# A change to a kernel

A Trainium2 kernel in raw Bass. Each change is traced through the code before it is run; then its result is given, and at the end why.

## The inputs

From the reference program:

~~~python
kernel_name = 'mk_gnn_resnorm_d4_gnn_r64_ef5f40'
~~~

The reference program's inputs, by name, type and shape:

~~~text
x: float32 [50000, 256]
src: int32 [12500]
dst: int32 [12500]
edge_attr_8: float32 [12500, 8]
edge_weight: float32 [12500]
L0_gnn_eps: float32 [1]
L0_gnn_W1: float32 [256, 256]
L0_gnn_b1: float32 [256]
L0_gnn_g1: float32 [256]
L0_gnn_be1: float32 [256]
L0_gnn_W2: float32 [256, 256]
L0_gnn_b2: float32 [256]
L0_gnn_g2: float32 [256]
L0_gnn_be2: float32 [256]
L1_gnn_W: float32 [4, 256, 64]
L1_gnn_a: float32 [4, 1, 128]
L2_gnn_Wq: float32 [256, 256]
L2_gnn_Wk: float32 [256, 256]
L2_gnn_Wv: float32 [256, 256]
L2_gnn_Wo: float32 [256, 256]
L3_gnn_W: float32 [256, 256]
L3_gnn_att_src: float32 [4, 64]
L3_gnn_att_dst: float32 [4, 64]
L3_gnn_bias: float32 [256]
~~~

## The kernel

This version passes the check below. Parts that the changes do not touch are left out, as marked.

~~~python
from contextlib import ExitStack
import concourse.bass as bass
import concourse.mybir as mybir
import numpy as np
F32 = mybir.dt.float32
I32 = mybir.dt.int32
BF16 = mybir.dt.bfloat16
F32R = mybir.dt.float32r
ALU = mybir.AluOpType
ACT = mybir.ActivationFunctionType
X = mybir.AxisListType.X
N, F, E = 50000, 256, 12500
P = 125
T = E // P
CH = 4 * P
NCH = N // CH
KH = F // 128
# ... lines 18 to 42 left out
    def __init__(self, eng, sem, base=0):
        self.eng, self.sem, self.base, self.n = eng, sem, base, 0
# ... lines 45 to 52 left out
def stages(eng, steps, tiles=100, total=None):
# ... lines 54 to 83 left out
    def sb(self, name, shape, dt=F32):
        return self.ctx.enter_context(self.nc.sbuf_tensor(f"{self.name}_{name}", shape, dt))
    def ps(self, name, shape, dt=F32):
        return self.ctx.enter_context(self.nc.psum_tensor(f"{self.name}_{name}", shape, dt))
    def sem(self, name):
        s = self.nc.alloc_semaphore(f"{self.name}_{name}")
        self.sems.append(s)
        return s
# ... lines 92 to 112 left out
def setup(nc, env, d):
    ph = Phase(nc, "setup")
    s_dma, s_g, s_g2, s_v = ph.sem("dma"), ph.sem("masks"), ph.sem("iota"), ph.sem("steps")
# ... lines 116 to 123 left out
    rest, part = ph.sb("rest", [3, F]), ph.sb("part", [3, F], BF16)
    w_gat, w_self = env["w_gat"], env["w_self"]
# ... lines 126 to 187 left out
            ch.step(dve.tensor_scalar(env["bias_all"][:, :], env["bias_all"][:, :], 1.0, None, ALU.add))
            ch.step(dve.memset(env["one3"][:, :], 1.0))
            ch.step(dve.tensor_copy(rest[:, :], env["bias_all"][0:3, :]))
# ... lines 191 to 194 left out
                ch.step(dve.tensor_copy(env["bias3"][:, :], part[:, :]) if n == 0 else
                        dve.tensor_tensor(env["bias3"][:, :], env["bias3"][:, :], part[:, :], ALU.add))
# ... lines 197 to 202 left out
def histogram(nc, env):
    ph = Phase(nc, "hist")
    hot = ph.sb("hot", [P, 2, 2, 2, 256], BF16)
    count = ph.sb("count", [128, 2, 2, 256])
# ... lines 207 to 214 left out
    s_v, s_all, s_tot, s_off, s_one = ph.sem("steps"), ph.sem("counted"), ph.sem("totals"), ph.sem("offsets"), ph.sem("ones")
    base = env["base"]
    with nc.Block() as block:
# ... lines 218 to 249 left out
        def _(pe):
# ... lines 251 to 262 left out
            mm = pe.matmul(acc[:, 1, :], env["ident_bf"][:, :], env["zrow"][:, :], start=False, stop=True,
                           skip_group_check=True)
# ... lines 265 to 276 left out
    ph = Phase(nc, "rank")
# ... lines 278 to 299 left out
        ph.sem(n) for n in ("hot", "keyb", "table", "hotT", "counted", "transposed", "looked", "same_before", "found",
                            "place", "xc", "gram", "seed", "ones"))
# ... lines 302 to 460 left out
def segments(nc, env):
    ph = Phase(nc, "seg")
# ... lines 463 to 469 left out
    s_dma, s_v, s_m, s_t, s_n = ph.sem("loads"), ph.sem("steps"), ph.sem("minus"), ph.sem("rows"), ph.sem("first")
# ... lines 471 to 518 left out
def gin_edges(nc, env, d):
    ph = Phase(nc, "gin")
# ... lines 521 to 526 left out
    cps = ph.ps("carried", [P, 512])
    s_d, s_s, s_sc = ([ph.sem(f"{n}{k}") for k in range(RING)] for n in ("dst_rows", "src_rows", "stored"))
    (s_ix, s_wx, s_msg, s_hs, s_acc, s_lead, s_am, s_row, s_both, s_gr, s_init, s_c) = (
        ph.sem(n) for n in ("index", "write_index", "message", "scaled", "summed", "lead_summed", "emitted", "rows_ready", "both", "gram",
                            "init", "carried"))
    with nc.Block() as block:
# ... lines 533 to 552 left out
        def _(act):
            def index(at):
# ... lines 555 to 639 left out
def rsqrt(act, ch, out, tmp, in_):
    ch.step(act.activation(tmp, in_, ACT.Ln))
    ch.step(act.activation(out, tmp, ACT.Exp, scale=-0.5))
def moments(nc, env):
    ph = Phase(nc, "mom")
# ... lines 645 to 648 left out
    s_v, s_z, s_q, s_a, s_w = ph.sem("steps"), ph.sem("z"), ph.sem("sums"), ph.sem("rsqrt"), ph.sem("var")
# ... lines 650 to 700 left out
    def count(self, per=1, plus=0):
        if isinstance(self.turn, int):
            return per * (self.turn * self.unroll + self.a) + plus
        return self.turn * (per * self.unroll) + (per * self.a + plus)
    def slot(self, ring):
        return self.a % ring
# ... lines 707 to 716 left out
def wait(eng, sem, value):
    if not (isinstance(value, int) and value <= 0):
        eng.wait_ge(sem, value)
RING = 4
def run_stages(eng, steps, total, tiles=100, unroll=RING, behind=4):
    most = max(lag for lag, _ in steps)
    head = unroll * -(-(most + behind) // unroll)
    for t in range(head):
        for lag, step in steps:
            if 0 <= t - lag < total:
                step(At(0, unroll, t - lag))
    with eng.Fori(head // unroll, tiles // unroll) as turn:
        for a in range(unroll):
            for lag, step in steps:
                step(At(turn, unroll, a - lag))
    for t in range(unroll * (tiles // unroll), total + most):
        for lag, step in steps:
            if 0 <= t - lag < total:
                step(At(0, unroll, t - lag))
# ... lines 736 to 744 left out
def row_moments(dve, rows, s_rows, st, s_st, mv, s_mv, q, neg, s_q, s_used, s_hold, counted=2):
# ... lines 746 to 750 left out
    def aggregate(at):
# ... lines 752 to 771 left out
def mlp(nc, env):
    ph = Phase(nc, "mlp")
# ... lines 774 to 782 left out
    tp, y1, y2 = ph.ps("tp", [128, 2, KH, 512]), ph.ps("y1", [128, KH, 512]), ph.ps("y2", [128, KH, 512])
    s_h, s_o = ph.pair("h"), ph.pair("y2_stored")
    s_t, s_hT, s_1, s_r, s_2, s_y, s_st = (ph.sem(n) for n in ("transposed", "hT", "y1", "r", "y2", "y2_copied", "stats"))
    s_v, s_a, s_w = ph.sem("steps"), ph.sem("rsqrt"), ph.sem("var")
    s_hi, s_rp, s_split, s_wp = (ph.sem(n) for n in ("r_rounded", "r_rest", "w_steps", "w_parts"))
    aff = env["affine"]
    pairs = ((0, 0), (0, 1), (1, 0))
    h_v = env["H"].rearrange("(c p j) f -> c p j f", p=P, j=4)
    with nc.Block() as block:
# ... lines 792 to 807 left out
        def _(pe):
            pe.wait_ge(s_wp, 1)
            def product(out, m, w, rows, s):
                terms = [(k, a, b) for k in range(KH) for a, b in pairs]
# ... lines 812 to 861 left out
        def _(pool):
            def rest(at):
                s = at.slot(2)
                for m in range(KH):
                    pool.wait_ge(s_r, at.count(KH, m + 1))
                    pool.wait_ge(s_hi, at.count(KH, m + 1))
                    pool.tensor_tensor(rp[:, s, 1, m, :], r[:, s, m, :], rp[:, s, 0, m, :], ALU.subtract).then_inc(s_rp, 1)
            run_stages(pool, [(0, rest)], NCH, NCH, unroll=2)
        @block.vector
        def _(dve):
# ... lines 872 to 876 left out
            def copies(at):
# ... lines 878 to 880 left out
                for k in range(KH):
                    dve.tensor_copy(hT[:, s, 0, k, :], tp[:, s, k, 0:CH]).then_inc(s_hT, 1)
                dve.wait_ge(s_hT, at.count(2 * KH, KH))
                for k in range(KH):
                    dve.tensor_tensor(hT[:, s, 1, k, :], tp[:, s, k, 0:CH], hT[:, s, 0, k, :], ALU.subtract).then_inc(s_hT, 1)
            def stat(at):
                s = at.slot(2)
                for m in range(KH):
                    dve.wait_ge(s_y, at.count(KH, m + 1))
                    dve.bn_stats(stats[:, m, at.col, :].rearrange("p o n -> p (o n)"), y[:, s, m, :]).then_inc(s_st, 1)
            run_stages(dve, [(3, stat), (0, copies)], NCH, NCH, unroll=2)
            ch = Chain(dve, s_v)
            dve.wait_ge(s_st, KH * NCH)
# ... lines 894 to 901 left out
def nodes(nc, env, d):
    ph = Phase(nc, "nodes")
    J, HC, LONG = 2, CH // 2, 2 * RING
# ... lines 905 to 908 left out
    x3T, ex = ph.sb("x3T", [128, RING, KH, HC]), ph.sb("exp", [P, RING, J, F])
    el, v, out = ph.sb("elu", [P, RING, J, F]), ph.sb("v", [P, RING, J, F]), ph.sb("out", [P, RING, J, F])
# ... lines 911 to 914 left out
    zp, tp, xp = ph.ps("zp", [P, 2, J, F]), ph.ps("tp", [128, 2, KH, 256]), ph.ps("xp", [P, 2, J, F])
    s_y, s_x, o_1, o_2, o_o = (ph.pair(n) for n in ("y_loaded", "x_loaded", "x1_stored", "x2_stored", "out_stored"))
    (s_z, s_zp, s_u, s_q, s_r, s_nm, s_x1, s_x2, s_x3, s_t3, s_c3, s_xp, s_ex, s_el, s_v, s_q2, s_r2, s_out) = (
        ph.sem(n) for n in ("z", "zp", "u", "q", "r", "nm", "x1", "x2", "x3", "x3T", "x3T_copied", "xp", "exp", "elu", "v", "q2", "r2", "out"))
    s_st1, s_st2, s_mv1, s_mv2, c_ra, c_rb, s_hold, s_hold_p = (
        ph.sem(n) for n in ("stats1", "stats2", "mv1", "mv2", "rsqrt_a", "rsqrt_b", "hold", "hold_pool"))
    aff, w_self = env["affine"], env["w_self"]
    x_v, x1_v, x2_v, out_v = (a.rearrange("(c p j) f -> c p j f", p=P, j=4) for a in (d["x"], env["X1"], env["X2"], d["out"]))
    tiles = 2 * NCH
    with nc.Block() as block:
        @block.sync
        def _(sp):
            def load(at):
# ... lines 928 to 931 left out
                wait(sp, s_u, at.count(2, 2 - 4))
# ... lines 933 to 940 left out
            def store(at):
                sp.wait_ge(s_x1, at.count(2 * J, 2 * J))
                put(x1_v, at, x1, o_1)
                sp.wait_ge(s_x2, at.count(2 * J, 2 * J))
                put(x2_v, at, x2, o_2)
            def store_out(at):
                sp.wait_ge(s_out, at.count(2 * J, 2 * J))
# ... lines 948 to 953 left out
        def _(pe):
            def turn_z(at):
                s, b = at.slot(RING), at.slot(2)
                pe.wait_ge(s_z, at.count(2, 2))
                wait(pe, s_u, at.count(1, -1))
# ... lines 959 to 962 left out
            def turn_x3(at):
                s, b = at.slot(RING), at.slot(2)
                pe.wait_ge(s_x3, at.count(J, J))
                wait(pe, s_c3, at.count(1, -1))
                for k in range(KH):
                    for j in range(J):
                        mm = pe.transpose(tp[:, b, k, P * j:P * j + P], x3[:, at.slot(LONG), j, 128 * k:128 * k + 128], env["ident"][0:P, 0:P])
                mm.then_inc(s_t3, 1)
            def product(at):
                s, b = at.slot(RING), at.slot(2)
                pe.wait_ge(s_c3, at.count(1, 1))
                wait(pe, s_el, at.count(1, -1))
                for j in range(J):
                    for k in range(KH):
                        pe.matmul(xp[:, b, j, :], x3T[:, s, k, P * j:P * j + P], w_self[:, k, 0:F], start=(k == 0), stop=False)
                    mm = pe.matmul(xp[:, b, j, :], env["one3"][:, 0:P], env["bias3"][:, :], start=False, stop=True)
                mm.then_inc(s_xp, 1)
            run_stages(pe, [(8, product), (6, turn_x3), (1, turn_z)], tiles, tiles, LONG, LONG)
        @block.scalar
        def _(act):
            def relu(at):
# ... lines 984 to 986 left out
                for m in range(KH):
                    act.activation(z[:, s, m, :], y[:, c, m, HC * h:HC * h + HC], ACT.Relu, bias=aff[:, 3, m:m + 1],
                                   scale=aff[:, 2, m:m + 1]).then_inc(s_z, 1)
            def rsqrt1(at):
                s = at.slot(RING)
                act.wait_ge(s_q, at.count(3, 3))
                wait(act, s_x1, at.count(J, J - J * RING))
                wait(act, s_x2, at.count(J, J - J * RING))
                wait(act, s_nm, at.count(1, 1 - RING))
                ch = Chain(act, c_ra, at.count(2))
                rsqrt(act, ch, r[:, s, :, :], lnq[:, s, :, :], q[:, s, :, :])
                act.sem_inc(s_r, 1)
            def third(at):
                s = at.slot(RING)
                act.wait_ge(s_nm, at.count(1, 1))
                wait(act, s_t3, at.count(1, 1 - LONG))
                wait(act, s_v, at.count(1, 1 - LONG))
                for j in range(J):
                    act.activation(x3[:, at.slot(LONG), j, :], u[:, s, j, :], ACT.Identity, bias=nm[:, s, 2, j:j + 1],
                                   scale=r[:, s, 2, j:j + 1]).then_inc(s_x3, 1)
            def copy_x3(at):
                s, b = at.slot(RING), at.slot(2)
                act.wait_ge(s_t3, at.count(1, 1))
                wait(act, s_xp, at.count(1, 1 - RING))
                act.copy(x3T[:, s, :, :], tp[:, b, :, 0:HC]).then_inc(s_c3, 1)
            def exps(at):
                s, b = at.slot(RING), at.slot(2)
                act.wait_ge(s_xp, at.count(1, 1))
                wait(act, s_el, at.count(1, 1 - RING))
                act.activation(ex[:, s, :, :], xp[:, b, :, :], ACT.Exp, bias=env["minus1"][0:P, :]).then_inc(s_ex, 1)
            def rsqrt2(at):
                s = at.slot(RING)
                act.wait_ge(s_q2, at.count(1, 1))
                wait(act, s_out, at.count(J, J - J * RING))
                ch = Chain(act, c_rb, at.count(2))
                rsqrt(act, ch, r2[:, s, :], lnq2[:, s, :], q2[:, s, :])
# ... lines 1023 to 1025 left out
        def _(dve):
            def add(at):
# ... lines 1028 to 1031 left out
                wait(dve, s_x2, at.count(J, J - J * RING))
                wait(dve, s_x3, at.count(J, J - J * RING))
                dve.tensor_tensor(u[:, s, :, :], zp[:, b, :, :], x[:, s, :, :], ALU.add).then_inc(s_u, 1)
            def stats_of(rows, s_rows, st, s_st, s_mv):
                def stats(at):
                    s = at.slot(RING)
                    dve.wait_ge(s_rows, at.count(1, 1))
                    wait(dve, s_mv, at.count(J, J - J * RING))
                    for j in range(J):
                        dve.bn_stats(st[:, s, j, :], rows[:, s, j, :]).then_inc(s_st, 1)
                return stats
            def moments_of(st, s_st, mv, s_mv, s_used, per=1):
                def aggregate(at):
                    s = at.slot(RING)
                    wait(dve, s_used, at.count(per, per - per * RING))
                    dve.wait_ge(s_st, at.count(J, J))
                    dve.sem_inc(s_hold, 1)
                    for j in range(J):
                        dve.bn_aggr(mv[:, s, j, :], st[:, s, j, :]).then_inc(s_mv, 1)
                return aggregate
            def variances1(at):
# ... lines 1053 to 1055 left out
                for k, (m, a) in enumerate(((1.0, EPS), (1.0 + EPS, EPS * EPS), (1.0 + EPS + EPS * EPS, EPS ** 3))):
                    dve.tensor_scalar(q[:, s, k, :], mv[:, s, :, 1], m, a, ALU.mult, ALU.add).then_inc(s_q, 1)
            def means(at):
# ... lines 1059 to 1061 left out
                wait(dve, s_x2, at.count(J, J - J * RING))
                wait(dve, s_x3, at.count(J, J - J * RING))
                dve.scalar_tensor_tensor(out=nm[:, s, :, :], in0=r[:, s, :, :], scalar=-1.0,
                                         in1=mv[:, s, :, 0].unsqueeze(1).broadcast_to([P, 3, J]), op0=ALU.mult, op1=ALU.mult).then_inc(s_nm, 1)
            def elus(at):
                s, b = at.slot(RING), at.slot(2)
                dve.wait_ge(s_ex, at.count(1, 1))
                wait(dve, s_v, at.count(1, 1 - RING))
                dve.scalar_tensor_tensor(out=el[:, s, :, :].rearrange("p j f -> p (j f)"), in0=ex[:, s, :, :].rearrange("p j f -> p (j f)"),
                                         scalar=1.0, in1=xp[:, b, :, :].rearrange("p j f -> p (j f)"), op0=ALU.min, op1=ALU.max).then_inc(s_el, 1)
# ... lines 1072 to 1076 left out
            def outs(at):
# ... lines 1078 to 1080 left out
                for j in range(J):
                    dve.tensor_scalar(out[:, s, j, :], v[:, s, j, :], mv2[:, s, j, 0:1], r2[:, s, j:j + 1],
                                      ALU.subtract, ALU.mult).then_inc(s_out, 1)
            stats1, stats2 = stats_of(u, s_u, st, s_st1, s_mv1), stats_of(v, s_v, st2, s_st2, s_mv2)
            aggregate1, aggregate2 = moments_of(st, s_st1, mv, s_mv1, s_nm), moments_of(st2, s_st2, mv2, s_mv2, s_out, J)
            run_stages(dve, [(13, outs), (2, add), (11, stats2), (9, elus), (2, stats1), (11, aggregate2), (4, means), (2, aggregate1),
                             (11, variances2), (2, variances1)], tiles, tiles, LONG, LONG)
        @block.gpsimd
        def _(pool):
            def first_two(at):
                s, c = at.slot(RING), at.slot(RING) // 2
                pool.wait_ge(s_nm, at.count(1, 1))
                for k, (dst, done, stored) in enumerate(((x1, s_x1, o_1), (x2, s_x2, o_2))):
# ... lines 1094 to 1098 left out
            def add(at):
                s = at.slot(RING)
                pool.wait_ge(s_el, at.count(1, 1))
                pool.wait_ge(s_x3, at.count(J, J))
                wait(pool, s_out, at.count(J, J - J * RING))
                pool.tensor_tensor(v[:, s, :, :], el[:, s, :, :], x3[:, at.slot(LONG), :, :], ALU.add).then_inc(s_v, 1)
            run_stages(pool, [(10, add), (5, first_two)], tiles, tiles, LONG, LONG)
    ph.end()
def gat_edges(nc, env, d):
    ph = Phase(nc, "gat")
    meta, carry = env["meta"][0], env["meta"][0]["carry"]
    w, ws, w_self = env["w_gat"], env["w_gat_s"], env["w_self"]
# ... lines 1111 to 1114 left out
    xT = ph.sb("xT", [128, RING, 4, P])
    low, hg, msg = ph.sb("low", [P, RING, HW]), ph.sb("hg", [P, RING, HW]), ph.sb("msg", [P, RING, F + H1])
    sc = ph.sb("scores", [P, RING, 4, H1])
    acc, lead = ph.sb("acc", [P, RING, F + H1]), ph.sb("lead", [P, F + H1])
    den, rr = ph.sb("den", [P, RING, H1]), ph.sb("rr", [P, RING, H1])
    hn, g, e1, e2 = (ph.sb(n, [P, RING, F]) for n in ("hn", "g", "e1", "e2"))
    elu, u, x2 = (ph.sb(n, [P, RING, F]) for n in ("elu", "u", "x2"))
# ... lines 1122 to 1128 stand in the diff
    tp3, xp, cps = ph.ps("tp3", [128, 4, 128]), ph.ps("xp", [P, 2, 512]), ph.ps("cps", [P, 512])
    s_d, s_s = [ph.sem(f"dst_rows{k}") for k in range(RING)], [ph.sem(f"src_rows{k}") for k in range(LONG)]
# ... lines 1131 to 1139 stand in the diff
        @block.gpsimd
        def _(pool):
            dram = Rows(ph, pool, N)
            def fetch(at):
                s, l = at.slot(RING), at.slot(LONG)
                wait(pool, s_t, at.count(1, 1 - RING))
                wait(pool, s_u, at.count(1, 1 - LONG))
                if at.is_lead:
                    pool.wait_ge(s_ix, 2 * T + 1)
                    dram.gather(xs[:, l, :], env["X1"], gix[:, l, 1:2], s_s[l])
                    return
                pool.wait_ge(s_ix, at.count(2, 2))
                dram.gather(xd[:, s, :], env["X1"], gix[:, l, 0:1], s_d[s])
                dram.gather(xs[:, l, :], env["X1"], gix[:, l, 1:2], s_s[l])
            def put_x(at):
# ... lines 1155 to 1158 left out
                pool.wait_ge(s_x2, at.count(1, 1))
                dram.scatter(env["X2"], wix[:, l:l + 1], x2[:, s, :], s_w2[s])
                pool.wait_ge(s_x3, at.count(1, 1))
                dram.scatter(env["X3"], wix[:, l:l + 1], x3[:, l, :], s_w3[s])
            def put_out(at):
                s, l = at.slot(RING), at.slot(LONG)
                pool.wait_ge(s_out, at.count(1, 1))
# ... lines 1166 to 1171 left out
        def _(pe):
            def carry_over(at):
                if at.is_lead:
                    pe.wait_ge(s_acc, T)
                    pe.matmul(cps[:, 0:F + H1], carry[:, :], acc[:, (T - 1) % RING, :], start=True, stop=True).then_inc(s_c, 1)
            def turn_rows(at):
# ... lines 1178 to 1182 left out
                wait(pe, s_xT, at.count(1, -1))
                for k in range(KH):
                    pe.transpose(tp[:, b, k, 0:P], xd[:, s, 128 * k:128 * k + 128], env["ident"][0:P, 0:P])
                for k in range(KH):
                    mm = pe.transpose(tp[:, b, 2 + k, 0:P], xs[:, l, 128 * k:128 * k + 128], env["ident"][0:P, 0:P])
                mm.then_inc(s_t, 1)
            def project(at):
# ... lines 1190 to 1192 left out
                pe.wait_ge(s_xT, at.count(1, 1))
                wait(pe, s_hg, at.count(1, -1))
                for k in range(KH):
                    pe.matmul(hp[:, b, 0:F + H1], xT[:, s, k, :], w[:, k, :], start=(k == 0), stop=(k == 1))
                for k in range(KH):
                    mm = pe.matmul(hp[:, b, F + H1:HW], xT[:, s, 2 + k, :], ws[:, k, :], start=(k == 0), stop=(k == 1),
                                   skip_group_check=True)
                mm.then_inc(s_hp, 1)
            def turn_x3(at):
                l = at.slot(LONG)
                pe.wait_ge(s_x3, at.count(1, 1))
                wait(pe, s_x3T, at.count(1, 0))
                for k in range(KH):
                    mm = pe.transpose(tp3[:, k, 0:P], x3[:, l, 128 * k:128 * k + 128], env["ident"][0:P, 0:P])
                mm.then_inc(s_t3, 1)
# ... lines 1208 to 1216 stand in the diff
        def _(act):
            def index(at):
                l = at.slot(LONG)
                wait(act, s_s[l], at.uses(LONG, 16))
                wait(act, s_d[at.slot(RING)], at.uses(RING, 16, -16))
                act.copy(gix[:, l, 1:2], meta["node"][:, at.col]).then_inc(s_ix, 1)
                if not at.is_lead:
                    act.copy(gix[:, l, 0:1], meta["other"][:, at.col]).then_inc(s_ix, 1)
            def copy_rows(at):
# ... lines 1226 to 1228 left out
                act.wait_ge(s_t, at.count(1, 1))
                wait(act, s_hp, at.count(1, 1 - RING))
                act.copy(xT[:, s, :, :], tp[:, b, :, 0:P]).then_inc(s_xT, 1)
            def weights(at):
# ... lines 1233 to 1237 left out
                act.activation(sc[:, s, 2, :], sc[:, s, 1, :], ACT.Exp, scale=-1.0).then_inc(s_e4, 1)
            def exps1(at):
# ... lines 1240 to 1242 left out
                act.activation(e1[:, s, :], g[:, s, :], ACT.Exp).then_inc(s_e1, 1)
            def exps2(at):
# ... lines 1245 to 1247 left out
                act.activation(e2[:, s, :], e1[:, s, :], ACT.Exp, bias=env["minus1"][0:P, :]).then_inc(s_e2, 1)
            def norm2(at):
                s, l = at.slot(RING), at.slot(LONG)
                act.wait_ge(s_q, at.count(3, 3))
                ch = Chain(act, ca, at.count(3))
                rsqrt(act, ch, r[:, s, :], lnq[:, s, :], q[:, s, :])
                ch.step(act.activation(nm[:, s, :], r[:, s, :], ACT.Copy, scale=neg[:, s, :]))
                wait(act, s_w2[s], at.uses(RING, 16))
                act.activation(x2[:, s, :], u[:, s, :], ACT.Identity, bias=nm[:, s, 0:1], scale=r[:, s, 0:1]).then_inc(s_x2, 1)
                wait(act, s_w3[s], at.uses(RING, 16, -16))
                wait(act, s_v, at.count(1, 1 - LONG))
                wait(act, s_t3, at.count(1, 1 - LONG))
                act.activation(x3[:, l, :], u[:, s, :], ACT.Identity, bias=nm[:, s, 1:2], scale=r[:, s, 1:2]).then_inc(s_x3, 1)
            def copy_x3(at):
                s = at.slot(RING)
                act.wait_ge(s_t3, at.count(1, 1))
# ... lines 1264 to 1273 stand in the diff
                             (6 + AHEAD, copy_x3), (5 + AHEAD, norm2), (AHEAD, copy_rows), (11 + AHEAD, norm_out)],
                       T + 1, **stages)
        @block.vector
        def _(dve):
            dve.memset(acc[:, RING - 1, :], 0.0).then_inc(s_init, 1)
            dve.memset(lead[:, :], 0.0).then_inc(s_init, 1)
            dve.wait_ge(s_init, 2)
# ... lines 1281 to 1297 left out
            def scores(at):
# ... lines 1299 to 1310 left out
            def keep_weights(at):
# ... lines 1312 to 1316 left out
            def messages(at):
# ... lines 1318 to 1321 left out
            def add(at):
# ... lines 1323 to 1325 left out
                if at.is_lead:
                    dve.wait_ge(s_lead, T)
                    dve.wait_ge(s_c, 1)
# ... lines 1329 to 1347 left out
            def reciprocals(at):
# ... lines 1349 to 1364 left out
            def elus(at):
                s = at.slot(RING)
                dve.wait_ge(s_e2, at.count(1, 1))
                wait(dve, s_u, at.count(1, 1 - RING))
                dve.scalar_tensor_tensor(out=elu[:, s, :], in0=hn[:, s, :], scalar=0.0, in1=e2[:, s, :],
                                         op0=ALU.max, op1=ALU.add).then_inc(s_elu, 1)
            def residual(at):
# ... lines 1372 to 1374 left out
                wait(dve, s_x3, at.count(1, 1 - RING))
                dve.scalar_tensor_tensor(out=u[:, s, :], in0=elu[:, s, :], scalar=-1.0, in1=xs[:, l, :],
                                         op0=ALU.add, op1=ALU.add).then_inc(s_u, 1)
            stats, aggregate, _ = row_moments(dve, u, s_u, st, s_st, mv, s_mv, q, neg, s_q, s_x3, s_hold, 3)
            def variances(at):
                s = at.slot(RING)
                dve.wait_ge(s_mv, at.count(1, 1))
                wait(dve, s_x3, at.count(1, 1 - RING))
# ... lines 1383 to 1398 stand in the diff
                dve.wait_ge(s_el, at.count(1, 1))
# ... lines 1400 to 1408 stand in the diff
    ph = Phase(nc, name)
    meta, key = env["meta"][1], env["srec"][1][:, :, 1]
    low = 1.0e38
    cut, cut_back = ph.sb("cut", [P, T]), ph.sb("cut_back", [P, T])
    run = ph.sb("run", [P, T, heads])
    ends = ph.sb("ends", [P, 2 * heads + 2, 128])
    penalty = ph.sb("penalty", [P, 2, 2, P])
# ... lines 1416 to 1418 left out
    s_v, s_ends, s_rows = ph.sem("steps"), ph.sem("ends"), ph.sem("rows")
    with nc.Block() as block:
        @block.vector
        def _(dve):
            ch = Chain(dve, s_v)
# ... lines 1424 to 1456 left out
class Sums:
    def __init__(self, ph, dve, meta, V, weights, acc, msg, lead, carried, heads):
        self.dve, self.meta, self.V, self.weights, self.heads = dve, meta, V, weights, heads
        self.acc, self.msg, self.lead, self.carried = acc, msg, lead, carried
        self.summed, self.sem_msg, self.sem_lead, self.sem_carry = (ph.sem(n) for n in ("summed", "messages", "lead_summed", "carried"))
    def messages(self, at):
# ... lines 1463 to 1465 left out
        a = self.weights[:, at.col, :].rearrange("p o h -> p (o h)")
# ... lines 1467 to 1471 left out
    def add(self, at):
        dve, s = self.dve, at.slot(RING)
        if at.is_lead:
            dve.wait_ge(self.sem_lead, T)
            dve.wait_ge(self.sem_carry, 1)
            dve.tensor_tensor(self.acc[:, s, :], self.carried, self.lead[:, :], ALU.add).then_inc(self.summed, 1)
# ... lines 1478 to 1489 left out
        dve.scalar_tensor_tensor(out=self.lead[:, :], in0=self.acc[:, s, :], scalar=self.meta["lead_end"][:, at.col],
                                 in1=self.lead[:, :], op0=ALU.mult, op1=ALU.add).then_inc(self.sem_lead, 1)
    def carry_over(self, pe, carry):
        pe.wait_ge(self.summed, T)
        pe.matmul(self.carried, carry[:, :], self.acc[:, (T - 1) % RING, :], start=True, stop=True).then_inc(self.sem_carry, 1)
def attention_scores(nc, env, V, score):
    ph = Phase(nc, "att1")
# ... lines 1497 to 1508 stand in the diff
            dram = Rows(ph, pool, N)
            def fetch(at):
                s = at.slot(RING)
                wait(pool, s_t, at.count(1, 1 - RING))
                wait(pool, s_o[s], at.uses(RING, 32))
                pool.tensor_copy(gix[:, s, 0:1], meta["node"][:, at.col]).then_inc(s_ix, 1)
                pool.tensor_copy(gix[:, s, 1:2], meta["other"][:, at.col]).then_inc(s_ix, 1)
                pool.wait_ge(s_ix, at.count(2, 2))
# ... lines 1517 to 1520 left out
        def _(sp):
            def keep(at):
                s = at.slot(RING)
                sp.wait_ge(s_d[s], at.uses(RING, 16, 16))
                for a, n in CUTS:
                    sp.dma_start(env["D2"][at.col, a:a + n, :].rearrange("o p f -> (o p) f"), xd[a:a + n, s, :]).then_inc(s_o[s], 16)
            run_stages(sp, [(0, keep)], T)
            for s in range(RING):
# ... lines 1529 to 1551 stand in the diff
        def _(act):
            def copy_rows(at):
# ... lines 1554 to 1560 stand in the diff
                wait(act, s_dot, at.count(1, 1 - RING))
                act.mul(qs[:, s, :], kq[:, b, F:2 * F], float(C2) ** 0.5).then_inc(s_qs, 1)
                act.copy(V[:, at.col, :].rearrange("p o f -> p (o f)"), vp[:, b, 0:F]).then_inc(s_V, 1)
# ... lines 1564 to 1569 stand in the diff
                dve.wait_ge(s_qs, at.count(1, 1))
                ch.step(dve.tensor_tensor(prod[:, s, :], kq[:, b, 0:F], qs[:, s, :], ALU.mult))
                ch.step(dve.tensor_reduce(dot[:, s, :], prod[:, s, :].rearrange("p (h c) -> p h c", h=H2), X, ALU.add))
# ... lines 1573 to 1579 stand in the diff
    meta, carry, w_o = env["meta"][1], env["meta"][1]["carry"], env["w_o"]
    W, LONG = F + H2, 2 * RING
    wix = ph.sb("wix", [P, RING], I32)
    xd, msg, acc, lead = ph.sb("xd", [P, LONG, F]), ph.sb("msg", [P, RING, W]), ph.sb("acc", [P, RING, W]), ph.sb("lead", [P, W])
    den, rr = ph.sb("den", [P, RING, H2]), ph.sb("rr", [P, RING, H2])
    on, onT = ph.sb("on", [P, RING, F]), ph.sb("onT", [128, RING, KH, P])
    u, x3 = ph.sb("u", [P, RING, F]), ph.sb("x3", [P, RING, F])
    st, mv, neg, q, lnq, r, nm = (ph.sb(n, [P, RING, k]) for n, k in (("st", 6), ("mv", 2), ("neg", 1), ("q", 1), ("lnq", 1), ("r", 1), ("nm", 1)))
    tp, op, cps = ph.ps("tp", [128, 2, 4, 128]), ph.ps("op", [P, 2, 512]), ph.ps("cps", [P, 512])
    s_l, s_w = [ph.sem(f"kept_rows{k}") for k in range(LONG)], [ph.sem(f"stored{k}") for k in range(RING)]
    (s_wx, s_a, s_den, s_rr, s_on, s_t, s_onT, s_o, s_u, s_st, s_mv, s_q, s_x3, s_init, s_hold, c0, ca) = (
        ph.sem(n) for n in ("windex", "weights", "den", "rr", "normed", "transposed", "copied", "product", "u", "stats", "mv", "q", "x3",
                            "init", "hold", "steps0", "rsqrt"))
    sums = Sums(ph, nc.vector, meta, V, score, acc, msg, lead, cps[:, 0:W], H2)
    with nc.Block() as block:
        @block.sync
        def _(sp):
            def load(at):
                s = at.slot(LONG)
                wait(sp, s_u, at.count(1, 1 - LONG))
# ... lines 1600 to 1603 left out
        def _(pool):
            dram = Rows(ph, pool, N)
            def put(at):
# ... lines 1607 to 1610 left out
                pool.wait_ge(s_x3, at.count(1, 1))
# ... lines 1612 to 1616 left out
        def _(pe):
            def turn(at):
# ... lines 1619 to 1621 left out
                for k in range(KH):
                    mm = pe.transpose(tp[:, b, k, 0:P], on[:, s, 128 * k:128 * k + 128], env["ident"][0:P, 0:P])
                mm.then_inc(s_t, 1)
            def product(at):
                s, b = at.slot(RING), at.slot(2)
                pe.wait_ge(s_onT, at.count(1, 1))
                wait(pe, s_u, at.count(1, -1))
# ... lines 1629 to 1636 left out
        def _(act):
            act.wait_ge(s_a, 1)
            act.activation(score[:, :, :], score[:, :, :], ACT.Exp).then_inc(s_a, 1)
            def copy(at):
                s, b = at.slot(RING), at.slot(2)
                act.wait_ge(s_t, at.count(1, 1))
                wait(act, s_o, at.count(1, 1 - RING))
                act.copy(onT[:, s, :, :], tp[:, b, 0:KH, 0:P]).then_inc(s_onT, 1)
            def norm(at):
                normalise(act, ca, at, s_q, q, lnq, r, neg, nm, u, x3, s_w, s_x3)
            run_stages(act, [(4, norm), (0, copy)], T + 1)
        @block.vector
        def _(dve):
            dve.memset(acc[:, RING - 1, :], 0.0).then_inc(s_init, 1)
            dve.memset(lead[:, :], 0.0).then_inc(s_init, 1)
            ch = Chain(dve, c0)
            ch.step(dve.tensor_tensor(score[:, :, :], score[:, :, :], most[:, :, :], ALU.subtract))
            dve.sem_inc(s_a, 1)
            dve.wait_ge(s_a, 2)
            dve.wait_ge(s_init, 2)
# ... lines 1657 to 1665 left out
            def reciprocals(at):
# ... lines 1667 to 1670 left out
            def quotients(at):
                s = at.slot(RING)
                dve.wait_ge(s_rr, at.count(1, 1))
                wait(dve, s_t, at.count(1, 1 - RING))
# ... lines 1675 to 1677 left out
            def residual(at):
# ... lines 1679 to 1681 left out
                wait(dve, s_x3, at.count(1, 1 - RING))
                dve.tensor_tensor(u[:, s, :], op[:, b, 0:F], xd[:, at.slot(LONG), :], ALU.add).then_inc(s_u, 1)
            stats, aggregate, last = row_moments(dve, u, s_u, st, s_st, mv, s_mv, q, neg, s_q, s_x3, s_hold)
            run_stages(dve, [(0, sums.messages), (3, residual), (0, add), (4, stats), (0, sums.keep_lead), (0, denominators),
                             (4, aggregate), (1, quotients), (0, reciprocals), (4, last)], T + 1, unroll=LONG, behind=LONG)
# ... lines 1687 to 1695 left out
def self_scores(nc, env, V, edge, loop):
    ph = Phase(nc, "self1")
    meta, w = env["meta"][1], env["w_self"]
    gix = ph.sb("gix", [P, RING, 2], I32)
    xd, xs = ph.sb("xd", [P, RING, F]), ph.sb("xs", [P, RING, F])
    xT = ph.sb("xT", [128, RING, 4, P])
    a_s, hd, sc = ph.sb("a_s", [P, RING, H1]), ph.sb("hd", [P, RING, F + 8]), ph.sb("sc", [P, RING, 2, H1])
    tp, sp_, dp = ph.ps("tp", [128, 2, 4, 128]), ph.ps("src", [P, 2, 512]), ph.ps("dst", [P, 2, 512])
    s_d, s_s, s_o, s_o2 = ([ph.sem(f"{n}{k}") for k in range(RING)] for n in ("dst_rows", "src_rows", "kept", "kept_h"))
    s_ix, s_t, s_xT, s_p, s_V, s_hd, s_sc, c1 = (ph.sem(n) for n in ("index", "transposed", "xT", "projected", "v", "hd", "scored", "steps"))
    with nc.Block() as block:
        @block.gpsimd
        def _(pool):
            dram = Rows(ph, pool, N)
            def fetch(at):
                s = at.slot(RING)
                wait(pool, s_t, at.count(1, 1 - RING))
                wait(pool, s_o[s], at.uses(RING, 32))
                pool.tensor_copy(gix[:, s, 0:1], meta["node"][:, at.col]).then_inc(s_ix, 1)
                pool.tensor_copy(gix[:, s, 1:2], meta["other"][:, at.col]).then_inc(s_ix, 1)
                pool.wait_ge(s_ix, at.count(2, 2))
# ... lines 1717 to 1736 left out
        def _(pe):
            def turn_rows(at):
# ... lines 1739 to 1741 left out
                wait(pe, s_xT, at.count(1, -1))
                for n, rows in enumerate((xs, xd)):
                    for k in range(KH):
                        mm = pe.transpose(tp[:, b, 2 * n + k, 0:P], rows[:, s, 128 * k:128 * k + 128], env["ident"][0:P, 0:P])
                mm.then_inc(s_t, 1)
            def project(at):
                s, b = at.slot(RING), at.slot(2)
                pe.wait_ge(s_xT, at.count(1, 1))
                wait(pe, s_V, at.count(2, -2))
                wait(pe, s_hd, at.count(1, -1))
                for out, x0, n in ((sp_[:, b, 0:F + 4], 0, F + 4), (dp[:, b, 0:F + 8], 2, F + 8)):
                    for k in range(KH):
                        mm = pe.matmul(out, xT[:, s, x0 + k, :], w[:, k, 0:n], start=(k == 0), stop=(k == 1))
                mm.then_inc(s_p, 1)
            run_stages(pe, [(0, turn_rows), (1, project)], T)
        @block.scalar
        def _(act):
            def copy_rows(at):
                s, b = at.slot(RING), at.slot(2)
                act.wait_ge(s_t, at.count(1, 1))
                wait(act, s_p, at.count(1, 1 - RING))
                act.copy(xT[:, s, :, :], tp[:, b, :, 0:P]).then_inc(s_xT, 1)
            def copy_out(at):
                s, b = at.slot(RING), at.slot(2)
                act.wait_ge(s_p, at.count(1, 1))
                wait(act, s_sc, at.count(1, 1 - RING))
                act.copy(V[:, at.col, :].rearrange("p o f -> p (o f)"), sp_[:, b, 0:F]).then_inc(s_V, 1)
                act.copy(a_s[:, s, :], sp_[:, b, F:F + H1]).then_inc(s_V, 1)
                wait(act, s_o2[s], at.uses(RING, 32))
                act.copy(hd[:, s, :], dp[:, b, 0:F + 8]).then_inc(s_hd, 1)
            run_stages(act, [(0, copy_rows), (1, copy_out)], T)
        @block.vector
        def _(dve):
            def scores(at):
                s = at.slot(RING)
                ch = Chain(dve, c1, at.count(4))
                dve.wait_ge(s_V, at.count(2, 2))
# ... lines 1779 to 1785 left out
            run_stages(dve, [(1, scores)], T)
    ph.end()
def self_sums(nc, env, d, V, edge, loop, most):
    ph = Phase(nc, "self2")
# ... lines 1790 to 1795 left out
    t1, ex, v, out = (ph.sb(n, [P, RING, F]) for n in ("t1", "ex", "v", "out"))
# ... lines 1797 to 1799 left out
    (s_wx, s_a, s_own, s_den, s_rr, s_tot, s_quot, s_t1, s_ex, s_el, s_v, s_st, s_mv, s_q, s_out, s_init, s_hold, c0, ca) = (
        ph.sem(n) for n in ("windex", "weights", "own", "den", "rr", "totals", "quotients", "t1", "exp", "elu", "v", "stats", "mv", "q", "out",
                            "init", "hold", "steps0", "rsqrt"))
# ... lines 1803 to 1809 left out
    with nc.Block() as block:
        @block.sync
        def _(sp):
            def load(at):
                s = at.slot(LONG)
                wait(sp, s_v, at.count(1, 1 - LONG))
# ... lines 1816 to 1859 left out
        def _(dve):
# ... lines 1861 to 1882 left out
            def reciprocals(at):
# ... lines 1884 to 1896 left out
            def biased(at):
                s = at.slot(RING)
                dve.wait_ge(s_quot, at.count(1, 1))
                dve.tensor_tensor(t1[:, s, :], t1[:, s, :], env["bias_all"][0:P, :], ALU.add).then_inc(s_t1, 1)
            def elus(at):
# ... lines 1902 to 1904 left out
            stats, aggregate, last = row_moments(dve, v, s_v, st, s_st, mv, s_mv, q, neg, s_q, s_out, s_hold)
# ... lines 1906 to 1918 left out
    ph = Phase(nc, "larger")
# ... lines 1920 to 1928 left out
        def sb(name, shape, dt=F32):
            return ctx.enter_context(nc.sbuf_tensor(name, shape, dt))
        scratch = (lambda n, s: (debug or {}).get(n) if (debug or {}).get(n) is not None else nc.dram_tensor(n, s, F32, kind="Internal").ap())
        env = {
            "ident": sb("ident", [128, 128]), "ident_bf": sb("ident_bf", [128, 128], BF16),
            "before": sb("before", [128, 128]), "after": sb("after", [128, 128]), "ones": sb("ones", [128, 128]),
            "iota_row": sb("iota_row", [128, 256], BF16),
            "zrow": sb("zrow", [128, 512], BF16), "zcol": sb("zcol", [128, 128]), "zwide": sb("zwide", [128, F + 4]),
            "onep": sb("onep", [128, 1]), "minus1": sb("minus1", [128, 1]),
            "one3": sb("one3", [3, 128], BF16), "bias3": sb("bias3", [3, F], BF16), "bias_all": sb("bias_all", [128, F]),
# ... lines 1939 to 1941 left out
            "w_self": sb("w_self", [128, KH, F + 8]), "w_kv": sb("w_kv", [128, KH, 2 * F]),
            "w_q": sb("w_q", [128, KH, F]), "w_o": sb("w_o", [128, KH, F]),
# ... lines 1944 to 2007 left out
~~~

## The check

Each version is built for the chip and then run in the instruction-level simulator with its race detector on. The run must end, and the outputs must be finite and agree with the reference within bounds. A version can fail by a data race, a semaphore race, a deadlock, NaN or inf, wrong values, a read of memory that it has not written, or a refusal by the build. The simulator fills memory that was never written with NaN and refuses most reads of bytes that still belong to an earlier tile.

## Change 1, to the kernel above

~~~diff
--- before.py
+++ after.py
@@ -1122,7 +1122,7 @@
     x3 = ph.sb("x3", [P, LONG, F])
     st, mv, q, lnq, r, nm = (ph.sb(n, [P, RING, k]) for n, k in (("st", 6), ("mv", 2), ("q", 2), ("lnq", 2), ("r", 2), ("nm", 2)))
     x3T = ph.sb("x3T", [128, RING, KH, P])
-    t1, ex, el, v, out = (ph.sb(n, [P, RING, F]) for n in ("t1", "ex", "el", "v", "out"))
+    ex, el, v, out = (ph.sb(n, [P, RING, F]) for n in ("ex", "el", "v", "out"))
     neg, neg3 = ph.sb("neg", [P, RING, 1]), ph.sb("neg3", [P, RING, 1])
     st3, mv3, q3, lnq3, r3, nm3 = (ph.sb(n, [P, RING, k]) for n, k in (("st3", 6), ("mv3", 2), ("q3", 1), ("lnq3", 1), ("r3", 1), ("nm3", 1)))
     tp, hp = ph.ps("tp", [128, 2, 4, 128]), ph.ps("hp", [P, 2, 512])
@@ -1131,9 +1131,9 @@
     s_w2, s_w3, s_wo = ([ph.sem(f"{n}{k}") for k in range(RING)] for n in ("x2_stored", "x3_stored", "out_stored"))
     names = ("index", "windex", "transposed", "xT", "projected", "low", "h", "score", "leaky", "weights", "weights_kept", "messages",
              "summed", "lead_summed", "den", "rr", "quotients", "minimum", "exp1", "exp2", "elu", "u", "stats", "mv", "q", "x2", "x3",
-             "x3_transposed", "x3T", "xp", "exp3", "t1", "elu3", "v", "stats3", "mv3", "q3", "out", "rsqrt", "rsqrt3", "init", "carried", "hold")
+             "x3_transposed", "x3T", "xp", "exp3", "elu3", "v", "stats3", "mv3", "q3", "out", "rsqrt", "rsqrt3", "init", "carried", "hold")
     (s_ix, s_wx, s_t, s_xT, s_hp, s_low, s_hg, s_sc0, s_sc, s_e4, s_e, s_m, s_acc, s_lead, s_den, s_rr, s_hn, s_g, s_e1, s_e2, s_elu,
-     s_u, s_st, s_mv, s_q, s_x2, s_x3, s_t3, s_x3T, s_xp, s_ex, s_t1, s_el, s_v, s_st3, s_mv3, s_q3, s_out, ca, cb, s_init, s_c,
+     s_u, s_st, s_mv, s_q, s_x2, s_x3, s_t3, s_x3T, s_xp, s_ex, s_el, s_v, s_st3, s_mv3, s_q3, s_out, ca, cb, s_init, s_c,
      s_hold) = (ph.sem(n) for n in names)
     stages, AHEAD = dict(unroll=LONG, behind=LONG), 3
     with nc.Block() as block:
@@ -1208,9 +1208,10 @@
             def product(at):
                 s, b = at.slot(RING), at.slot(2)
                 pe.wait_ge(s_x3T, at.count(1, 1))
-                wait(pe, s_t1, at.count(1, -1))
+                wait(pe, s_el, at.count(1, -1))
                 for k in range(KH):
-                    mm = pe.matmul(xp[:, b, 0:F], x3T[:, s, k, :], w_self[:, k, 0:F], start=(k == 0), stop=(k == 1))
+                    pe.matmul(xp[:, b, 0:F], x3T[:, s, k, :], w_self[:, k, 0:F], start=(k == 0), stop=False)
+                mm = pe.matmul(xp[:, b, 0:F], env["one3"][:, 0:P], env["bias3"][:, :], start=False, stop=True)
                 mm.then_inc(s_xp, 1)
             run_stages(pe, [(2, carry_over), (7, product), (6, turn_x3), (1, project), (0, turn_rows)], T + 1, **stages)
         @block.scalar
@@ -1264,10 +1265,10 @@
                 wait(act, s_xp, at.count(1, 1 - RING))
                 act.copy(x3T[:, s, :, :], tp3[:, 0:KH, 0:P]).then_inc(s_x3T, 1)
             def exps3(at):
-                s = at.slot(RING)
-                act.wait_ge(s_t1, at.count(1, 1))
+                s, b = at.slot(RING), at.slot(2)
+                act.wait_ge(s_xp, at.count(1, 1))
                 wait(act, s_el, at.count(1, 1 - RING))
-                act.activation(ex[:, s, :], t1[:, s, :], ACT.Exp, bias=env["minus1"][0:P, :]).then_inc(s_ex, 1)
+                act.activation(ex[:, s, :], xp[:, b, 0:F], ACT.Exp, bias=env["minus1"][0:P, :]).then_inc(s_ex, 1)
             def norm_out(at):
                 normalise(act, cb, at, s_q3, q3, lnq3, r3, neg3, nm3, v, out, s_wo, s_out)
             run_stages(act, [(0, index), (2 + AHEAD, weights), (3 + AHEAD, exps1), (8 + AHEAD, exps3), (3 + AHEAD, exps2),
@@ -1383,16 +1384,11 @@
                 dve.tensor_scalar(q[:, s, 0:1], mv[:, s, 1:2], EPS, None, ALU.add).then_inc(s_q, 1)
                 dve.tensor_scalar(q[:, s, 1:2], mv[:, s, 1:2], 1.0 + EPS, EPS * EPS, ALU.mult, ALU.add).then_inc(s_q, 1)
                 dve.tensor_scalar(neg[:, s, :], mv[:, s, 0:1], -1.0, None, ALU.mult).then_inc(s_q, 1)
-            def biased(at):
-                s, b = at.slot(RING), at.slot(2)
-                dve.wait_ge(s_xp, at.count(1, 1))
-                wait(dve, s_el, at.count(1, 1 - RING))
-                dve.tensor_tensor(t1[:, s, :], xp[:, b, 0:F], env["bias_all"][0:P, :], ALU.add).then_inc(s_t1, 1)
             def elus3(at):
-                s = at.slot(RING)
+                s, b = at.slot(RING), at.slot(2)
                 dve.wait_ge(s_ex, at.count(1, 1))
                 wait(dve, s_v, at.count(1, 1 - RING))
-                dve.scalar_tensor_tensor(out=el[:, s, :], in0=ex[:, s, :], scalar=1.0, in1=t1[:, s, :],
+                dve.scalar_tensor_tensor(out=el[:, s, :], in0=ex[:, s, :], scalar=1.0, in1=xp[:, b, 0:F],
                                          op0=ALU.min, op1=ALU.max).then_inc(s_el, 1)
             def residual3(at):
                 s, l = at.slot(RING), at.slot(LONG)
@@ -1400,9 +1396,9 @@
                 wait(dve, s_out, at.count(1, 1 - RING))
                 dve.tensor_tensor(v[:, s, :], el[:, s, :], x3[:, l, :], ALU.add).then_inc(s_v, 1)
             stats3, aggregate3, last3 = row_moments(dve, v, s_v, st3, s_st3, mv3, s_mv3, q3, neg3, s_q3, s_out, s_hold)
-            run_stages(dve, [(10, stats3), (8, biased), (10, aggregate3), (2, keep_weights), (4, elus), (10, last3), (2, messages),
+            run_stages(dve, [(9, elus3), (10, stats3), (10, aggregate3), (2, keep_weights), (4, elus), (10, last3), (2, messages),
                              (4, residual), (1, lows), (2, add), (4, stats), (1, projections), (2, denominators), (2, keep_lead),
-                             (9, elus3), (4, aggregate), (2, reciprocals), (1, scores), (9, residual3), (4, variances),
+                             (4, aggregate), (2, reciprocals), (1, scores), (9, residual3), (4, variances),
                              (2, quotients), (1, leaky), (2, minima)], T + 1, **stages)
     ph.end()
 def segment_max(nc, env, name, value, most, heads):
@@ -1497,12 +1493,14 @@
     meta, rec = env["meta"][1], env["srec"][1]
     gix = ph.sb("gix", [P, RING, 2], I32)
     xd, xs = ph.sb("xd", [P, RING, F]), ph.sb("xs", [P, RING, F])
-    xT = ph.sb("xT", [128, RING, 4, P])
+    xT = ph.sb("xT", [128, RING, 2, 4, P], F32R)
+    wp = ph.sb("w_parts", [128, 2, KH, 3 * F], F32R)
     qs, prod, dot = ph.sb("qs", [P, RING, F]), ph.sb("prod", [P, RING, F]), ph.sb("dot", [P, RING, H2])
     tp, kq, vp = ph.ps("tp", [128, 2, 4, 128]), ph.ps("kq", [P, 2, 512]), ph.ps("vp", [P, 2, 512])
     s_d, s_s, s_o = ([ph.sem(f"{n}{k}") for k in range(RING)] for n in ("dst_rows", "src_rows", "kept"))
-    s_ix, s_t, s_xT, s_p, s_qs, s_V, s_dot, c1 = (ph.sem(n) for n in ("index", "transposed", "xT", "projected", "q", "v", "scored", "steps"))
-    w_kv, w_q = env["w_kv"], env["w_q"]
+    s_ix, s_t, s_xT, s_rest, s_p, s_qs, s_V, s_dot, c1, s_wr, s_wp = (
+        ph.sem(n) for n in ("index", "transposed", "xT", "xT_rest", "projected", "q", "v", "scored", "steps", "w_rounded", "w_parts"))
+    pairs = ((0, 0), (0, 1), (1, 0))
     with nc.Block() as block:
         @block.gpsimd
         def _(pool):
@@ -1529,23 +1527,26 @@
                 sp.wait_ge(s_o[s], 32 * (T // RING))
         @block.tensor
         def _(pe):
+            pe.wait_ge(s_wp, 2)
             def turn_rows(at):
                 s, b = at.slot(RING), at.slot(2)
                 pe.wait_ge(s_d[s], at.uses(RING, 16, 16))
                 pe.wait_ge(s_s[s], at.uses(RING, 16, 16))
-                wait(pe, s_xT, at.count(1, -1))
+                wait(pe, s_rest, at.count(1, -1))
                 for n, rows in enumerate((xs, xd)):
                     for k in range(KH):
                         mm = pe.transpose(tp[:, b, 2 * n + k, 0:P], rows[:, s, 128 * k:128 * k + 128], env["ident"][0:P, 0:P])
                 mm.then_inc(s_t, 1)
             def project(at):
                 s, b = at.slot(RING), at.slot(2)
-                pe.wait_ge(s_xT, at.count(1, 1))
+                pe.wait_ge(s_rest, at.count(1, 1))
                 wait(pe, s_dot, at.count(1, -1))
                 wait(pe, s_V, at.count(1, -1))
-                for out, x0, w in ((kq[:, b, F:2 * F], 2, w_q[:, :, :]), (kq[:, b, 0:F], 0, w_kv[:, :, 0:F]), (vp[:, b, 0:F], 0, w_kv[:, :, F:2 * F])):
-                    for k in range(KH):
-                        mm = pe.matmul(out, xT[:, s, x0 + k, :], w[:, k, :], start=(k == 0), stop=(k == 1), skip_group_check=True)
+                for out, x0, w0 in ((kq[:, b, F:2 * F], 2, 2 * F), (kq[:, b, 0:F], 0, 0), (vp[:, b, 0:F], 0, F)):
+                    terms = [(k, i, j) for k in range(KH) for i, j in pairs]
+                    for k, i, j in terms:
+                        mm = pe.matmul(out, xT[:, s, i, x0 + k, :], wp[:, j, k, w0:w0 + F], start=((k, i, j) == terms[0]),
+                                       stop=((k, i, j) == terms[-1]), skip_group_check=True)
                 mm.then_inc(s_p, 1)
             run_stages(pe, [(0, turn_rows), (1, project)], T)
         @block.scalar
@@ -1554,7 +1555,7 @@
                 s, b = at.slot(RING), at.slot(2)
                 act.wait_ge(s_t, at.count(1, 1))
                 wait(act, s_p, at.count(1, 1 - RING))
-                act.copy(xT[:, s, :, :], tp[:, b, :, 0:P]).then_inc(s_xT, 1)
+                act.copy(xT[:, s, 0, :, :], tp[:, b, :, 0:P]).then_inc(s_xT, 1)
             def copy_out(at):
                 s, b = at.slot(RING), at.slot(2)
                 act.wait_ge(s_p, at.count(1, 1))
@@ -1564,6 +1565,16 @@
             run_stages(act, [(0, copy_rows), (1, copy_out)], T)
         @block.vector
         def _(dve):
+            weights = ((0, 2 * F, env["w_kv"]), (2 * F, 3 * F, env["w_q"]))
+            for a, e, w in weights:
+                dve.tensor_copy(wp[:, 0, :, a:e], w[:, :, :]).then_inc(s_wr, 1)
+            dve.wait_ge(s_wr, 2)
+            for a, e, w in weights:
+                dve.tensor_tensor(wp[:, 1, :, a:e], w[:, :, :], wp[:, 0, :, a:e], ALU.subtract).then_inc(s_wp, 1)
+            def rest(at):
+                s, b = at.slot(RING), at.slot(2)
+                dve.wait_ge(s_xT, at.count(1, 1))
+                dve.tensor_tensor(xT[:, s, 1, :, :], tp[:, b, :, 0:P], xT[:, s, 0, :, :], ALU.subtract).then_inc(s_rest, 1)
             def dots(at):
                 s, b = at.slot(RING), at.slot(2)
                 ch = Chain(dve, c1, at.count(3))
@@ -1573,7 +1584,7 @@
                 ch.step(dve.tensor_tensor(score[:, at.col, :].rearrange("p o h -> p (o h)"), dot[:, s, :],
                                           rec[:, at.col, 4:4 + H2].rearrange("p o h -> p (o h)"), ALU.add))
                 dve.sem_inc(s_dot, 1)
-            run_stages(dve, [(1, dots)], T)
+            run_stages(dve, [(0, rest), (1, dots)], T)
     ph.end()
 def attention_sums(nc, env, V, score, most):
     ph = Phase(nc, "att2")
~~~

### Trace

1. The hunks, in order.
- gat_edges tiles: `t1` is removed.
- gat_edges names: "t1" and `s_t1` are removed.
- `product` (PE): its wait moves from `s_t1` to `s_el`, and a matmul of `one3` and `bias3` into `xp[:, b, 0:F]` closes the group.
- `exps3` (ACT): waits on `s_xp` and reads `xp` in PSUM.
- `biased` (DVE) is removed, and `elus3` reads `xp` as in1.
- DVE stage list: `biased` leaves, and `elus3` (lag 9) moves to the front.
- attention_scores tiles: `xT` becomes [128,4,2,4,125] F32R, `wp` [128,2,2,768] F32R is new, and so are `s_rest`, `s_wr` and `s_wp`.
- PE there: waits on `s_wp` and `s_rest`, with six matmuls per output.
- ACT there: writes `xT[:, s, 0]`.
- DVE there: a prologue fills `wp`, and a stage `rest` writes `xT[:, s, 1]`.

2. Names. Does the tuple still line up? The string "t1" stood between "exp3" and "elu3"; `s_t1` stood between `s_ex` and `s_el`. One of each is gone from the same place, so each later name keeps its semaphore. The printed uses of `t1` in gat_edges are all in the removed lines. In attention_scores eleven targets meet eleven strings: index, transposed, xT, xT_rest, projected, q, v, scored, steps, w_rounded, w_parts. The tensor and the semaphore both called "w_parts" do not clash by kind: gat_edges already holds a tensor and a semaphore both named "x3T".

3. Bias by matmul. `one3` is [3,128] BF16 and `bias3` [3,F] BF16. `env["one3"][:, 0:P]` gives K=3, M=125, and the moving operand is [3,256], so the output [125,256] matches `xp[:, b, 0:F]`. The flags run start at k=0, then two without, with stop on the last, in one bank. The Trainium skill's PSUM page says that a matmul without the first flag adds where the written bit is set, and k=0 sets it in every column. Is the value the same? `bias3` is summed from parts taken from `rest`, itself copied from `bias_all[0:3]`; the masking lines are left out. nodes forms the same ELU from the same `w_self`, `one3` and `bias3`, with the same min/max form. So `xp` now holds what `t1` held, up to rounding.

4. Reuse of `xp`. [P,2,512] fp32 is one 2 KiB bank per b. Trip 0: `product` waits for -1, skipped. Trip 1: 0, skipped. Trip 2 writes bank 0 and needs `s_el` >= 1, so elus3(0) is done; that waited on `s_ex` >= 1, so exps3(0) has read the bank too. Trip 50 needs 49, that is elus3(48), same bank. The lead trip, 100, needs 99, elus3(98). Could ACT and DVE meet in one bank? elus3(t) starts after exps3(t); exps3(t+1) is in the other bank, and exps3(t+2) waits behind product(t+2), which waits for elus3(t). Every pair in a bank is ordered.

5. Waits that left with `biased`. Its `s_xp` wait is now in `exps3`, and reaches `elus3` through `s_ex`. Its `s_el` wait guarded `t1`, which no longer exists. `ex` slot reuse: exps3(4) needs `s_el` >= 1. `el` slot reuse: elus3(4) needs `s_v` >= 1, residual3(0). elus3 has one PSUM tensor input, `xp`, and one SBUF input, so the one-PSUM-input rule for VectorE holds.

6. Does the new order lock up? Take i as the trip of PE and DVE, with ACT's stages shifted by AHEAD. elus3(t) heads DVE trip t+9. It needs exps3(t), ACT trip t+8, which needs product(t), PE trip t+7. That needs copy_x3(t), ACT t+6, and elus3(t-2), the head of DVE trip t+7. That in turn needs exps3(t-2), ACT t+6, where weights(t+4) and exps1(t+3) stand before it; their producers by name, leaky(t+4) and minima(t+3), belong to DVE trip t+5. The chain never goes forward in trips.

7. Within one trip, DVE t+7 needs project(t+6) from PE t+7, which stands behind product(t) and turn_x3(t+1). product(t) needs only the head of DVE t+7, which is passed before any stage waiting for project. turn_x3(t+1) needs norm2(t+1), ACT t+6, and variances(t+1), DVE t+5. No loop closes. At the end carry_over(100) in PE trip 102 needs add(99), DVE trip 101, whose head elus3(92) needs PE trip 99. The drain runs through.

8. `wp`. Part 0 columns 0:512 take `w_kv` [128,2,512], and 512:768 take `w_q` [128,2,256]; shapes match. Two increments of `s_wr`, a wait for 2, then two subtractions and `s_wp` = 2. PE waits for 2 before anything else, and DVE's prologue waits for nothing from PE. Column starts w0 = 512, 0 and 256 pick q, k and v, as the old triples did.

9. `tp` and `xT`. Each b of `tp` is 4*128*4 = 2048 bytes, one bank. turn_rows(2) needs `s_rest` >= 1; rest(0) waited on `s_xT` >= 1, so both readers are done. rest(t) reads the bank after copy_rows(t), while ACT goes on to the other bank. copy_rows(4) needs `s_p` >= 1, and project(0) waited for rest(0), so slot 0 has no reader left. rest(4) writes after `s_xT` >= 5, behind that same `s_p`. At trip 50, rest needs 51 and turn_rows needs 49; at 99, 100 and 98. project(99) needs `s_rest` >= 100, which rest(99) supplies.

10. Order in attention_scores. DVE trip i does rest(i), then dots(i-1). rest(i) needs turn_rows(i), first in PE trip i, which needs rest(i-2). project(i-1) needs rest(i-1) and dots(i-3). All are earlier, so there is no cycle.

11. Groups in `kq`. The q group runs to its stop before the k group starts in the same bank. Clearing bits leaves the data, and q is not added to again. Six terms, (0,0), (0,1), (1,0) for each k, are distinct, so start and stop fire once each.

12. Legality of F32R. Both operands are F32R, and part 0 is written through an F32R output by ACT or DVE, part 1 by DVE from a PSUM fp32 and an SBUF F32R input. mlp does the same split on DVE. New here is a stationary operand of 125 columns; the moving operand is 256 wide. The Trainium skill gives no rule against 125 columns for float32r, so this remains a residual doubt. Dropping the low×low product costs little.

13. Space. `xT` grows 8000 to 16000 bytes and `wp` adds 2*2*768*4 = 12288, about 20 KiB per partition in this phase. The phase's own tiles come to roughly 44 KiB. The full total rests on left-out lines and cannot be formed.

14. Weighing. No fault was met. The riskiest new access is `product` overwriting an `xp` bank that two engines now read, closed by `wait(pe, s_el, at.count(1, -1))` together with elus3's wait on `s_ex`. What remains open is a build refusal over space or the 125-column F32R operand. The forecast is a pass.

Verdict before the run: it passes the check (chance of passing: 85 in 100).

### Result

The version passed the check.

## Why change 1 passed

A near version deadlocked:

~~~text
DeadlockException: Deadlock detected!
simulate(): machine quiescent with 19 timeline(s) still parked — deadlock:
  Core 0: PE waits for DVE, DVE waits for PE.
  The program has branches, so an instruction said to be still to come may never run.
  Core 0: PE is stuck at I-8588 (Matmult, kernel.py:1213): gat_elu3 (Sem155) is 0 and must be >= 1. DVE I-11240 (TensorScalarPtr, kernel.py:1391) would add 1, but comes 13 instructions after I-11218, where DVE is stuck; 36 more instructions would add to it.
  Core 0: DVE is stuck at I-11218 (EventSemaphore, just before kernel.py:1289): gat_projected (Sem128) is 8 and must be >= 9. PE I-8600 (Matmult, kernel.py:1198) would a
~~~

From that version to this one:

~~~diff
--- before.py
+++ after.py
@@ -1397,7 +1397,7 @@
                 dve.tensor_tensor(v[:, s, :], el[:, s, :], x3[:, l, :], ALU.add).then_inc(s_v, 1)
             stats3, aggregate3, last3 = row_moments(dve, v, s_v, st3, s_st3, mv3, s_mv3, q3, neg3, s_q3, s_out, s_hold)
-            run_stages(dve, [(10, stats3), (10, aggregate3), (2, keep_weights), (4, elus), (10, last3), (2, messages),
+            run_stages(dve, [(9, elus3), (10, stats3), (10, aggregate3), (2, keep_weights), (4, elus), (10, last3), (2, messages),
                              (4, residual), (1, lows), (2, add), (4, stats), (1, projections), (2, denominators), (2, keep_lead),
-                             (9, elus3), (4, aggregate), (2, reciprocals), (1, scores), (9, residual3), (4, variances),
+                             (4, aggregate), (2, reciprocals), (1, scores), (9, residual3), (4, variances),
                              (2, quotients), (1, leaky), (2, minima)], T + 1, **stages)
     ph.end()
~~~

The riskiest point is the new wait in `product`, `wait(pe, s_el, at.count(1, -1))`. It makes PE wait for `elus3` two tiles back, and `(9, elus3)` of that tile falls in the DVE trip with the same number as the PE trip of `(7, product)` of the later tile: 9 + 0 = 7 + 2.

In PE's list `(7, product)` stands before `(1, project)`. In PE trip 9, `product` of tile 2 must finish waiting before `project` of tile 8 can issue. In DVE trip 9, `elus3` of tile 0 must therefore come before any stage that needs tile 8's projection. Putting `(9, elus3)` first in the list does that.

The near version put it after `(1, lows)` and `(1, projections)`. Its message shows the cycle. PE is stuck with `gat_elu3` at 0, needing 1, which is the wait of `product` for tile 2. DVE is stuck with `gat_projected` at 8, needing 9, which is tile 8. The increment PE needs, I-11240, lies 13 instructions after I-11218, where DVE stands. The blocked DVE line is not printed; a lag-1 stage is likely.

The rule comes from the code and the message: each engine's list runs in order, so a wait must not need work that the other engine has queued behind a stage which itself waits for work behind that wait. The same `s_el` wait, through `s_ex`, also keeps both readers of an `xp` bank ahead of its next writer.

The trace in hindsight. The forecast was right. Step 7 decided it: "product(t) needs only the head of DVE t+7, which is passed before any stage waiting for project". With t = 2 this is PE trip 9 and DVE trip 9, exactly where the near version locks. Step 4 closes the bank reuse.

One detail of step 12 is false: only part 1 of `xT` is formed from a PSUM input, while part 1 of `wp` is subtracted from two SBUF inputs, `w` and `wp[:, 0, :, a:e]`. Nothing in the forecast rests on it.

Step 6 relied on left-out bodies for the producers of `weights` and `exps1`. Step 12's claim that 125 stationary columns are new rested on `mlp` lines that are left out. Step 13 could not form the total. The result settles space and the F32R operands for the build and the simulator only; the chip is not run.

To carry over. When a consumer of a PSUM bank moves to a later stage and the producer's wait is moved to it, compare their trips by lag and, where they fall in the same trip or the consumer's is the later, check that no stage ahead of the consumer waits for work queued behind that producer.
